# A change to a kernel

A Trainium2 kernel in raw Bass. Each change is traced through the code before it is run; then its result is given, and at the end why.

## The inputs

From the reference program:

~~~python
kernel_name = 'mk_flamingo_gated_d1_seqx_r4_c8a348'
~~~

The reference program's inputs, by name, type and shape:

~~~text
x: float32 [4, 512, 256]
ctx_1024: float32 [4, 512, 256]
g_xattn: float32 [1]
g_ffn: float32 [1]
L0_xattn_wq: float32 [1024, 256]
L0_xattn_wk: float32 [1024, 256]
L0_xattn_wv: float32 [1024, 256]
L0_xattn_wo: float32 [256, 1024]
L0_ffn_shared_up: float32 [2, 128, 256]
L0_ffn_shared_down: float32 [2, 256, 128]
L0_ffn_routed_up: float32 [16, 128, 256]
L0_ffn_routed_down: float32 [16, 256, 128]
L0_ffn_router_w: float32 [16, 256]
~~~

## The kernel

This version passes the check below.

~~~python
from contextlib import ExitStack
import numpy as np
from concourse import mybir
F32 = mybir.dt.float32
F32R = mybir.dt.float32r
ALU = mybir.AluOpType
ACT = mybir.ActivationFunctionType
AX_X = mybir.AxisListType.X
P = 128
B, L, D = 4, 512, 256
H, DH, W = 16, 64, 64
HALF = DH // 2
ROPE_BASE = 10000.0
KC = D // P
TT = L // P
G = 4
GD = G * DH
GROUPS = H // G
UNITS = B * GROUPS
CHUNKS = UNITS * G
NS, NR, TOPK = 2, 16, 4
NE = NS + NR
SENT = 8 - TOPK
EPS = 1e-5
SCALE = float(DH) ** -0.5
MASKED = -1e30
PIECE = KC * D
WPIECES = 4 * GROUPS
RAW = 4
def products(stationary, moving):
    (sh, sl), (mh, ml) = stationary, moving
    return ((sh, mh), (sh, ml), (sl, mh))
def build(nc, x_d, ctx_d, gx_d, gf_d, w_d, e_d, rw_d, cos_d, sin_d, mask_d, ident_d, out_d):
    with ExitStack() as ctx:
        def sb(name, shape, dt=F32):
            return ctx.enter_context(nc.sbuf_tensor(name, shape, dt))
        def sem(name):
            return ctx.enter_context(nc.semaphore(name))
        x = sb("x", [P, B, TT, D])
        wh = sb("wh", [P, NE, PIECE], F32R)
        wl = sb("wl", [P, NE, PIECE], F32R)
        raw = sb("raw", [P, RAW, PIECE])
        xTh = [sb(f"xTh{i}", [P, KC, L], F32R) for i in range(2)]
        xTl = [sb(f"xTl{i}", [P, KC, L], F32R) for i in range(2)]
        craw = sb("craw", [P, KC, L])
        cos = sb("cos", [P, L])
        sin = sb("sin", [P, 2, L])
        mask = sb("mask", [P, 2, P])
        ident = sb("ident", [P, P])
        xn = sb("xn", [P, TT, D])
        stats = sb("stats", [P, TT, 6])
        mv = sb("mv", [P, TT, 2])
        vare = sb("vare", [P, TT])
        rstd = sb("rstd", [P, TT])
        mhalf = sb("mhalf", [P, TT])
        gates_in = sb("gates_in", [P, 2])
        tg = sb("tg", [P, 2])
        rw = sb("rw", [P, KC, NR])
        rwh = sb("rwh", [P, KC, NR], F32R)
        rwl = sb("rwl", [P, KC, NR], F32R)
        sizes = dict(rot1=(2, 2, L), rot2=(2, 2, L), qT=(2, 2, L), kT=(2, 2, W + L),
                     v_al=(2, TT, GD), v_sh=(2, TT, GD))
        arena = sb("arena", [P, sum(int(np.prod(s)) for s in sizes.values())])
        cuts, at = {}, 0
        for name, (a, b, c) in sizes.items():
            cuts[name] = arena[:, at:at + a * b * c].rearrange("p (a b c) -> p a b c", a=a, b=b)
            at += a * b * c
        rot1, rot2 = cuts["rot1"], cuts["rot2"]
        qT, kT = cuts["qT"], cuts["kT"]
        v_al, v_sh = cuts["v_al"], cuts["v_sh"]
        gate_bc = arena[:, 0:NR * L].rearrange("p (e n) -> p e n", e=NR)
        sneg = sb("sneg", [P, 2, TT, P])
        prob = sb("prob", [P, 3, TT, P])
        pT = sb("pT", [P, 4, TT, P])
        nmax = sb("nmax", [P, 4, TT])
        rsum = sb("rsum", [P, 4, TT])
        rinv = sb("rinv", [P, 2, TT])
        oTh = sb("oTh", [P, 2, L], F32R)
        oTl = sb("oTl", [P, 2, L], F32R)
        act_g = sneg[:, :, :, :].rearrange("p a t c -> p a (t c)")
        act_f = prob[:, :, :, :].rearrange("p a t c -> p a (t c)")
        lmax = sb("lmax", [P, TT])
        lex = sb("lex", [P, TT, NR])
        lexp = sb("lexp", [P, TT, NR])
        lsum = sb("lsum", [P, TT])
        linv = sb("linv", [P, TT])
        pr = sb("pr", [P, TT, NR + SENT])
        top = sb("top", [P, TT, 8])
        rep = sb("rep", [P, TT, NR + SENT])
        gate = sb("gate", [P, TT, NR])
        gT = craw[0:NR, 0, :]
        gT_d = nc.dram_tensor("gate_scratch", (B, NR, L), F32).ap()
        ring = [ctx.enter_context(nc.psum_tensor(f"ring{i}", [P, 2, L], F32)) for i in range(2)]
        psS = [ctx.enter_context(nc.psum_tensor(f"psS{i}", [P, TT, P], F32)) for i in range(2)]
        psT = ctx.enter_context(nc.psum_tensor("psT", [P, TT, P], F32))
        psO = ctx.enter_context(nc.psum_tensor("psO", [P, L], F32))
        in_x = [sem(f"in_x{b}") for b in range(B)]
        in_ctx = sem("in_ctx")
        in_raw = [sem(f"in_raw{i}") for i in range(RAW)]
        in_ident, in_rope = sem("in_ident"), sem("in_rope")
        in_const = sem("in_const")
        pool_init = sem("pool_init")
        w_hi = sem("w_hi")
        w_lo_v = sem("w_lo_v")
        w_lo_p = sem("w_lo_p")
        rw_hi, rw_lo = sem("rw_hi"), sem("rw_lo")
        c_hi, c_lo = sem("c_hi"), sem("c_lo")
        tg_done = sem("tg_done")
        ln_stat = sem("ln_stat")
        ln_rstd = sem("ln_rstd")
        ln_norm = sem("ln_norm")
        xT_pe, xT_hi, xT_lo = sem("xT_pe"), sem("xT_hi"), sem("xT_lo")
        qk_pe = [sem("q_pe"), sem("k_pe")]
        qk_mul = [sem("q_mul"), sem("k_mul")]
        qk_add = [sem("q_add"), sem("k_add")]
        q_in = [sem(f"q_in{i}") for i in range(2)]
        k_in = [sem(f"k_in{i}") for i in range(2)]
        v_pe, v_out = sem("v_pe"), sem("v_out")
        v_in = [sem(f"v_in{i}") for i in range(2)]
        s_pe, s_max, s_exp = sem("s_pe"), sem("s_max"), sem("s_exp")
        s_inv, s_norm = sem("s_inv"), sem("s_norm")
        p_pe, p_out = sem("p_pe"), sem("p_out")
        oT_pe, oT_hi, oT_lo = sem("oT_pe"), sem("oT_hi"), sem("oT_lo")
        y_pe, y_out = sem("y_pe"), sem("y_out")
        dve_link, pool_link = sem("dve_link"), sem("pool_link")
        r_pe, r_sub, r_exp, r_gate = sem("r_pe"), sem("r_sub"), sem("r_exp"), sem("r_gate")
        gT_pe, gT_out, gT_dram = sem("gT_pe"), sem("gT_out"), sem("gT_dram")
        gate_in = [sem(f"gate_in{i}") for i in range(NR)]
        up_pe, f_gelu, f_mul = sem("up_pe"), sem("f_gelu"), sem("f_mul")
        f_hi, f_lo, down_pe = sem("f_hi"), sem("f_lo"), sem("down_pe")
        z_out, out_done = sem("z_out"), sem("out_done")
        def slot(i):
            return i if i < NE else i - NE
        def expert_piece(e):
            return WPIECES + e
        prologue = [("ctx", 0), ("w", 0), ("w", 1), ("stat", 0), ("norm", 0), ("k", 0), ("w", 2),
                    ("xT", 0), ("v", 0), ("q", 0), ("w", 3), ("w", 4), ("w", 5), ("k", 1), ("v", 1),
                    ("w", 6), ("w", 7)]
        steps = []
        for c in range(CHUNKS + 4):
            u, k = divmod(c, 4)
            b, g = divmod(u, GROUPS)
            jobs = []
            if k == 0 and u + 1 < UNITS:
                jobs.append(("q", u + 1))
            if k == 1 and 1 <= u and u + 1 < UNITS:
                jobs.append(("k", u + 1))
            if k == 1 and g == 2 and b + 1 < B:
                jobs.append(("xT", b + 1))
            if k == 2 and 1 <= u and u + 1 < UNITS:
                jobs.append(("v", u + 1))
            if k == 3 and u >= 1:
                jobs.append(("y", u - 1))
            if k == 3 and g == 2 and b + 1 < B:
                jobs.append(("ctx", b + 1))
            if u < 2 and k >= 2:
                jobs += [("w", 8 + 4 * u + 2 * (k - 2)), ("w", 9 + 4 * u + 2 * (k - 2))]
            if k == 3 and g == 1 and b + 1 < B:
                jobs.append(("stat", b + 1))
            if k == 0 and g == 2 and b + 1 < B:
                jobs.append(("norm", b + 1))
            jobs += {(UNITS - 3, 1): [("stat", B)], (UNITS - 3, 3): [("norm", B)],
                     (UNITS - 2, 1): [("xT", B)], (UNITS - 2, 2): [("r", 0)],
                     (UNITS - 1, 0): [("gT", 0)]}.get((u, k), [])
            if (u, k) == (UNITS - 4, 0):
                jobs += [("w", expert_piece(e)) for e in range(NS)]
            if k == 0 and u >= UNITS - 2:
                first = NS + 4 * (u - (UNITS - 2))
                jobs += [("w", expert_piece(e)) for e in range(first, first + 4)]
            steps.append((c, jobs))
        attended = {2 * p + 4: p for p in range(CHUNKS // 2)}
        experts = [(b, e) for b in range(B) for e in range(NE)]
        N = len(experts)
        after = {n: [] for n in range(N + 2)}
        after[0] += [("w", expert_piece(e)) for e in range(NE - 4, NE)]
        for b in range(B - 1):
            for e, kind in ((1, "stat"), (2, "norm"), (4, "xT"), (7, "r"), (10, "gT")):
                after[b * NE + e].append((kind, b + 1 + (B if kind in ("stat", "norm", "xT") else 0)))
        for b in range(B):
            after[b * NE + NE + 1].append(("z", b))
        in_ring = ("xT", "q", "k", "v", "y", "r", "gT")
        jobs_a = [j for jobs in [prologue] + [jobs for _, jobs in steps] for j in jobs]
        ring_jobs = [j for j in jobs_a if j[0] in in_ring]
        ring_at = {j: n for n, j in enumerate(ring_jobs)}
        def banks(job):
            if job in ring_at:
                r = ring[ring_at[job] % 2]
                return [r[:, 0, :], r[:, 1, :]]
            return [psT[:, :, :].rearrange("p t c -> p (t c)"),
                    psO[:, :]]
        def both_banks(job):
            return ring[ring_at[job] % 2]
        def released(job):
            kind, n = job
            return {"xT": (xT_lo, n + 1), "q": (qk_mul[0], n + 1), "k": (qk_mul[1], n + 1),
                    "v": (v_out, n + 1), "y": (y_out, n + 1),
                    "r": (r_sub, n + 1), "gT": (gT_out, n + 1)}[kind]
        def fillings(u):
            return u // 2 + 1
        def side(j):
            return 0 if j < B else (j - B) % 2
        def wait_w_lo(eng, i):
            if i < 3:
                eng.wait_ge(w_lo_v, i + 1)
            else:
                eng.wait_ge(w_lo_p, i - 2)
        def wait_slot_free(eng, i):
            if i >= NE:
                g, m = divmod(slot(i), 4)
                eng.wait_ge(y_pe if m == 3 else v_pe, (B - 1) * GROUPS + g + 1)
        consts = 16 * 4
        block = ctx.enter_context(nc.Block())
        @block.sync
        def _(sp):
            def load_piece(i):
                if i >= RAW:
                    sp.wait_ge(w_hi, i - RAW + 1)
                    wait_w_lo(sp, i - RAW)
                src = w_d[i] if i < WPIECES else e_d[i - WPIECES]
                sp.dma_start(raw[:, i % RAW, :], src).then_inc(in_raw[i % RAW], 16)
            def load_ctx(b):
                if b:
                    sp.wait_ge(c_lo, b)
                sp.dma_start(craw[:, :, :], ctx_d[b]).then_inc(in_ctx, 16)
            def lay_heads(u, is_k):
                sp.wait_ge(qk_add[is_k], u + 1)
                if u >= 2:
                    sp.wait_ge(s_pe, G * (u - 1))
                if is_k and u < 2:
                    sp.wait_ge(pool_init, 1)
                for h in range(G):
                    for half in range(2):
                        row = (h % 2) * DH + half * HALF
                        dst = (kT[row:row + HALF, u % 2, h // 2, W:W + L] if is_k
                               else qT[row:row + HALF, u % 2, h // 2, :])
                        sp.dma_start(dst, rot1[h * HALF:(h + 1) * HALF, int(is_k), half, :]
                                     ).then_inc((k_in if is_k else q_in)[u % 2], 16)
            def shift_values(u):
                sp.wait_ge(v_out, u + 1)
                sp.dma_start(v_sh[W:P, u % 2, :, :], v_al[0:W, u % 2, :, :]).then_inc(v_in[u % 2], 16)
                sp.dma_start(v_sh[0:W, u % 2, 1:TT, :],
                             v_al[W:P, u % 2, 0:TT - 1, :]).then_inc(v_in[u % 2], 16)
            def spread_gates(b):
                sp.wait_ge(gT_out, b + 1)
                sp.dma_start(gT_d[b], gT).then_inc(gT_dram, 16)
                sp.wait_ge(gT_dram, 16 * (b + 1))
                for r in range(NR):
                    if b:
                        sp.wait_ge(f_mul, (b - 1) * NR + r + 1)
                    elif r == 0:
                        sp.wait_ge(s_pe, CHUNKS)
                    sp.dma_start(gate_bc[:, r, :],
                                 gT_d[b, r].partition_broadcast(P)).then_inc(gate_in[r], 16)
            load_ctx(0)
            sp.dma_start(x[:, 0, :, :], x_d[0]).then_inc(in_x[0], 16)
            load_piece(0)
            sp.dma_start(ident[:, :], ident_d).then_inc(in_ident, 16)
            load_piece(1)
            load_piece(2)
            sp.dma_start(cos[:, :], cos_d).then_inc(in_rope, 16)
            sp.dma_start(sin[:, :, :], sin_d).then_inc(in_rope, 16)
            load_piece(3)
            for dst, src in ((mask[:, :, :], mask_d), (rw[:, :, :], rw_d),
                             (gates_in[:, 0:1], gx_d.partition_broadcast(P)),
                             (gates_in[:, 1:2], gf_d.partition_broadcast(P))):
                sp.dma_start(dst, src).then_inc(in_const, 16)
            for b in range(1, B):
                sp.dma_start(x[:, b, :, :], x_d[b]).then_inc(in_x[b], 16)
            def store(b):
                sp.wait_ge(z_out, b + 1)
                sp.dma_start(out_d[b], x[:, b, :, :]).then_inc(out_done, 16)
            def do(job):
                kind, n = job
                if kind == "w" and n + RAW < WPIECES + NE:
                    load_piece(n + RAW)
                elif kind == "ctx" and n + 1 < B:
                    load_ctx(n + 1)
                elif kind in "qk":
                    lay_heads(n, kind == "k")
                elif kind == "v":
                    shift_values(n)
                elif kind == "gT":
                    spread_gates(n)
                elif kind == "z":
                    store(n)
            for job in jobs_a + [j for n in range(N + 2) for j in after[n]]:
                do(job)
            sp.wait_ge(out_done, 16 * B)
        @block.gpsimd
        def _(pool):
            links = [0]
            def link(ins):
                links[0] += 1
                ins.then_inc(pool_link, 1)
                pool.wait_ge(pool_link, links[0])
            pool.memset(kT[:, :, :, 0:W], 0.0)
            pool.memset(v_sh[0:W, :, 0, :], 0.0)
            pool.memset(pr[:, :, NR:], -1.0)
            pool.memset(mhalf[:, :], -0.5).then_inc(pool_init, 1)
            pool.wait_ge(pool_init, 1)
            def do(job):
                kind, n = job
                if kind == "w" and n >= 3:
                    pool.wait_ge(w_hi, n + 1)
                    pool.tensor_tensor(wl[:, slot(n), :], raw[:, n % RAW, :],
                                       wh[:, slot(n), :].bitcast(F32),
                                       ALU.subtract).then_inc(w_lo_p, 1)
                elif kind == "ctx" and n:
                    pool.wait_ge(c_hi, n + 1)
                    pool.tensor_tensor(xTl[1][:, :, :], craw[:, :, :], xTh[1][:, :, :].bitcast(F32),
                                       ALU.subtract).then_inc(c_lo, 1)
                elif kind in "qk":
                    i = "qk".index(kind)
                    pool.wait_ge(qk_mul[i], n + 1)
                    pool.tensor_tensor(rot1[:, i, :, :], rot1[:, i, :, :], rot2[:, i, :, :],
                                       ALU.add).then_inc(qk_add[i], 1)
                elif kind == "stat":
                    pool.wait_ge(ln_stat, n + 1)
                    link(pool.tensor_scalar(vare[:, :], mv[:, :, 1], EPS, None, ALU.add))
                    pool.tensor_tensor(rstd[:, :], vare[:, :], mhalf[:, :],
                                       ALU.pow).then_inc(ln_rstd, 1)
            for job in jobs_a + [j for n in range(N + 2) for j in after[n]]:
                do(job)
        @block.scalar
        def _(act):
            def round_bank_pair(dst, job, ready, done):
                act.wait_ge(ready, job[1] + 1)
                two = banks(job)
                if job in ring_at:
                    act.activation(dst[:, :, :], both_banks(job)[:, :, :], ACT.Copy).then_inc(done, 1)
                else:
                    act.activation(dst[:, 0, :], two[0], ACT.Copy)
                    act.activation(dst[:, 1, :], two[1], ACT.Copy).then_inc(done, 1)
            def do(job):
                kind, n = job
                if kind == "w":
                    act.wait_ge(in_raw[n % RAW], 16 * (n // RAW + 1))
                    wait_slot_free(act, n)
                    act.activation(wh[:, slot(n), :], raw[:, n % RAW, :], ACT.Copy).then_inc(w_hi, 1)
                elif kind == "ctx":
                    act.wait_ge(in_ctx, 16 * (n + 1))
                    if n:
                        act.wait_ge(v_pe, GROUPS * n)
                    act.activation(xTh[1][:, :, :], craw[:, :, :], ACT.Copy).then_inc(c_hi, 1)
                elif kind == "xT":
                    round_bank_pair(xTh[side(n)], job, xT_pe, xT_hi)
                elif kind == "v":
                    act.wait_ge(v_pe, n + 1)
                    if n >= 2:
                        act.wait_ge(oT_pe, 2 * (n - 1))
                        act.wait_ge(v_in[n % 2], 32 * (fillings(n) - 1))
                    act.activation(v_al[:, n % 2, :, :].rearrange("p t d -> p (t d)"),
                                   both_banks(job)[:, :, :].rearrange("p a n -> p (a n)"),
                                   ACT.Copy).then_inc(v_out, 1)
                elif kind == "r":
                    act.wait_ge(r_sub, n + 1)
                    act.activation(lexp[:, :, :], lex[:, :, :], ACT.Exp).then_inc(r_exp, 1)
            def softmax_numerator(c):
                act.wait_ge(s_max, c + 1)
                if c >= 3:
                    act.wait_ge(p_pe, c - 2)
                for t in range(TT):
                    last = act.activation(prob[:, c % 3, t, :], sneg[:, c % 2, t, :], ACT.Exp,
                                          bias=nmax[:, c % 4, t:t + 1], scale=-1.0,
                                          accum_out=rsum[:, c % 4, t:t + 1])
                last.then_inc(s_exp, 1)
            def copy_transposed(c):
                act.wait_ge(p_pe, c + 1)
                if c >= 4:
                    act.wait_ge(oT_pe, c // 2 - 1)
                act.activation(pT[:, c % 4, :, :], psT[:, :, :], ACT.Copy).then_inc(p_out, 1)
            def round_att(p):
                act.wait_ge(oT_pe, p + 1)
                if p >= 2:
                    act.wait_ge(y_pe, p // 2)
                act.activation(oTh[:, p % 2, :], psO[:, :], ACT.Copy).then_inc(oT_hi, 1)
            for job in prologue:
                do(job)
            act.wait_ge(in_const, consts)
            act.activation(tg[:, :], gates_in[:, :], ACT.Tanh).then_inc(tg_done, 1)
            act.activation(rwh[:, :, :], rw[:, :, :], ACT.Copy).then_inc(rw_hi, 1)
            for c, jobs in steps:
                if 3 <= c <= CHUNKS + 2:
                    copy_transposed(c - 3)
                if c < CHUNKS:
                    softmax_numerator(c)
                if c in attended:
                    round_att(attended[c])
                for job in jobs:
                    do(job)
            def gelu(n):
                act.wait_ge(up_pe, n + 1)
                if n >= 2:
                    act.wait_ge(f_lo, n - 1)
                act.activation(act_g[:, n % 2, :], ring[(n // 2) % 2][:, n % 2, :],
                               ACT.Gelu).then_inc(f_gelu, 1)
            def round_gated(n):
                b, e = experts[n]
                if e < NS:
                    act.wait_ge(f_gelu, n + 1)
                else:
                    act.wait_ge(f_mul, b * NR + e - NS + 1)
                if n < 2:
                    act.wait_ge(y_pe, UNITS)
                else:
                    act.wait_ge(down_pe, n - 1)
                src = act_g if e < NS else act_f
                act.activation(oTh[:, n % 2, :], src[:, n % 2, :], ACT.Copy).then_inc(f_hi, 1)
            for n in range(N + 2):
                if n < N:
                    gelu(n)
                if 1 <= n <= N:
                    round_gated(n - 1)
                for job in after[n]:
                    do(job)
        @block.vector
        def _(dve):
            links = [0]
            def link(ins):
                links[0] += 1
                ins.then_inc(dve_link, 1)
                dve.wait_ge(dve_link, links[0])
            def rest_bank_pair(dst, hi, job, hi_done, done):
                dve.wait_ge(hi_done, job[1] + 1)
                two = banks(job)
                if job in ring_at:
                    dve.tensor_tensor(dst[:, :, :], both_banks(job)[:, :, :], hi[:, :, :].bitcast(F32),
                                      ALU.subtract).then_inc(done, 1)
                else:
                    dve.tensor_tensor(dst[:, 0, :], two[0], hi[:, 0, :].bitcast(F32), ALU.subtract)
                    dve.tensor_tensor(dst[:, 1, :], two[1], hi[:, 1, :].bitcast(F32),
                                      ALU.subtract).then_inc(done, 1)
            def statistics(j):
                b = j % B
                if j < B:
                    dve.wait_ge(in_x[b], 16)
                else:
                    dve.wait_ge(y_out, GROUPS * (b + 1))
                for t in range(TT):
                    last = dve.bn_stats(stats[:, t, :], x[:, b, t, :])
                link(last)
                for t in range(TT):
                    last = dve.bn_aggr(mv[:, t, :], stats[:, t, :])
                last.then_inc(ln_stat, 1)
            def normalise(j):
                dve.wait_ge(ln_rstd, j + 1)
                if j:
                    dve.wait_ge(xT_pe, j)
                for t in range(TT):
                    last = dve.tensor_scalar(xn[:, t, :], x[:, j % B, t, :], mv[:, t, 0:1],
                                             rstd[:, t:t + 1], ALU.subtract, ALU.mult)
                last.then_inc(ln_norm, 1)
            def rotate(job):
                kind, u = job
                i = "qk".index(kind)
                dve.wait_ge(qk_pe[i], u + 1)
                if u == 0:
                    dve.wait_ge(in_rope, 32)
                else:
                    dve.wait_ge((k_in if kind == "k" else q_in)[(u - 1) % 2],
                                16 * 2 * G * fillings(u - 1))
                both = both_banks(job)
                dve.tensor_tensor(rot1[:, i, :, :], both[:, :, :],
                                  cos[:, :].unsqueeze(1).to_broadcast([P, 2, L]), ALU.mult)
                dve.tensor_tensor(rot2[:, i, :, :], both[:, ::-1, :], sin[:, :, :],
                                  ALU.mult).then_inc(qk_mul[i], 1)
            def router(b):
                job = ("r", b)
                logits = banks(job)[0][:, 0:TT * NR].rearrange("p (t e) -> p t e", t=TT)
                dve.wait_ge(r_pe, b + 1)
                link(dve.tensor_reduce(lmax[:, :], logits, AX_X, ALU.max))
                dve.tensor_tensor(lex[:, :, :], logits,
                                  lmax[:, :].unsqueeze(2).to_broadcast([P, TT, NR]),
                                  ALU.subtract).then_inc(r_sub, 1)
                dve.wait_ge(r_exp, b + 1)
                link(dve.tensor_reduce(lsum[:, :], lexp[:, :, :], AX_X, ALU.add))
                link(dve.reciprocal(linv[:, :], lsum[:, :]))
                if b == 0:
                    dve.wait_ge(pool_init, 1)
                link(dve.tensor_tensor(pr[:, :, 0:NR], lexp[:, :, :],
                                       linv[:, :].unsqueeze(2).to_broadcast([P, TT, NR]), ALU.mult))
                for t in range(TT):
                    last = dve.max(top[:, t, :], pr[:, t, 0:NR])
                link(last)
                link(dve.memset(top[:, :, TOPK:8], -1.0))
                for t in range(TT):
                    last = dve.match_replace(rep[:, t, :], top[:, t, :], pr[:, t, :], -2.0)
                link(last)
                if b:
                    dve.wait_ge(gT_pe, b)
                dve.scalar_tensor_tensor(gate[:, :, :], rep[:, :, 0:NR], -1.5, pr[:, :, 0:NR],
                                         ALU.is_lt, ALU.mult).then_inc(r_gate, 1)
            def do(job):
                kind, n = job
                if kind == "w" and n < 3:
                    dve.wait_ge(w_hi, n + 1)
                    dve.tensor_tensor(wl[:, slot(n), :], raw[:, n % RAW, :],
                                      wh[:, slot(n), :].bitcast(F32), ALU.subtract
                                      ).then_inc(w_lo_v, 1)
                elif kind == "ctx" and n == 0:
                    dve.wait_ge(c_hi, 1)
                    dve.tensor_tensor(xTl[1][:, :, :], craw[:, :, :], xTh[1][:, :, :].bitcast(F32),
                                      ALU.subtract).then_inc(c_lo, 1)
                elif kind == "stat":
                    statistics(n)
                elif kind == "norm":
                    normalise(n)
                elif kind == "xT":
                    rest_bank_pair(xTl[side(n)], xTh[side(n)], job, xT_hi, xT_lo)
                elif kind in "qk":
                    rotate(job)
                elif kind == "y":
                    b = n // GROUPS
                    dve.wait_ge(y_pe, n + 1)
                    if n:
                        dve.wait_ge(y_out, n)
                    else:
                        dve.wait_ge(tg_done, 1)
                    dve.scalar_tensor_tensor(x[:, b, :, :].rearrange("p t d -> p (t d)"),
                                             both_banks(job)[:, :, :].rearrange("p a n -> p (a n)"),
                                             tg[:, 0:1], x[:, b, :, :].rearrange("p t d -> p (t d)"),
                                             ALU.mult, ALU.add).then_inc(y_out, 1)
                elif kind == "r":
                    router(n)
                elif kind == "gT":
                    dve.wait_ge(gT_pe, n + 1)
                    if n:
                        dve.wait_ge(gT_dram, 16 * n)
                    dve.tensor_copy(gT, banks(job)[0][0:NR, :]).then_inc(gT_out, 1)
                elif kind == "z":
                    dve.wait_ge(down_pe, NE * (n + 1))
                    for i in range(2):
                        last = dve.scalar_tensor_tensor(
                            x[:, n, 2 * i:2 * i + 2, :].rearrange("p t d -> p (t d)"),
                            psS[i][:, :, :].rearrange("p t c -> p (t c)"), tg[:, 1:2],
                            x[:, n, 2 * i:2 * i + 2, :].rearrange("p t d -> p (t d)"),
                            ALU.mult, ALU.add)
                    last.then_inc(z_out, 1)
            def score_max(c):
                dve.wait_ge(s_pe, c + 1)
                if c == 0:
                    dve.wait_ge(in_const, consts)
                if c >= 2:
                    dve.wait_ge(s_exp, c - 1)
                for t in range(TT):
                    last = dve.tensor_tensor_reduce(sneg[:, c % 2, t, :], psS[c % 2][:, t, :],
                                                    mask[:, min(t, 1), :], -SCALE, -MASKED * 1e3,
                                                    ALU.add, ALU.min, nmax[:, c % 4, t:t + 1])
                last.then_inc(s_max, 1)
            def divide(c):
                dve.wait_ge(s_exp, c + 1)
                if c:
                    dve.wait_ge(s_norm, c)
                dve.reciprocal(rinv[:, c % 2, :], rsum[:, c % 4, :]).then_inc(s_inv, 1)
                dve.wait_ge(s_inv, c + 1)
                dve.tensor_tensor(prob[:, c % 3, :, :], prob[:, c % 3, :, :],
                                  rinv[:, c % 2, :].unsqueeze(2).to_broadcast([P, TT, P]),
                                  ALU.mult).then_inc(s_norm, 1)
            def rest_att(p):
                dve.wait_ge(oT_hi, p + 1)
                dve.tensor_tensor(oTl[:, p % 2, :], psO[:, :], oTh[:, p % 2, :].bitcast(F32),
                                  ALU.subtract).then_inc(oT_lo, 1)
            for job in prologue:
                do(job)
            dve.wait_ge(rw_hi, 1)
            dve.tensor_tensor(rwl[:, :, :], rw[:, :, :], rwh[:, :, :].bitcast(F32),
                              ALU.subtract).then_inc(rw_lo, 1)
            for c, jobs in steps:
                if c < CHUNKS:
                    score_max(c)
                if 1 <= c <= CHUNKS:
                    divide(c - 1)
                if c in attended:
                    rest_att(attended[c])
                for job in jobs:
                    do(job)
            def gated(n):
                b, e = experts[n]
                r = e - NS
                dve.wait_ge(f_gelu, n + 1)
                dve.wait_ge(gate_in[r], 16 * (b + 1))
                dve.wait_ge(f_hi, n - 1)
                dve.tensor_tensor(act_f[:, n % 2, :], act_g[:, n % 2, :], gate_bc[:, r, :],
                                  ALU.mult).then_inc(f_mul, 1)
            def rest_gated(n):
                b, e = experts[n]
                dve.wait_ge(f_hi, n + 1)
                src = act_g if e < NS else act_f
                dve.tensor_tensor(oTl[:, n % 2, :], src[:, n % 2, :], oTh[:, n % 2, :].bitcast(F32),
                                  ALU.subtract).then_inc(f_lo, 1)
            for n in range(N + 2):
                if n < N and experts[n][1] >= NS:
                    gated(n)
                if 1 <= n <= N:
                    rest_gated(n - 1)
                for job in after[n]:
                    do(job)
        @block.tensor
        def _(pe):
            def product(out, stationary, moving, start=True, stop=True, check=False):
                n = len(stationary)
                for i, (s, m) in enumerate(zip(stationary, moving)):
                    for j, (a, b) in enumerate(products(s, m)):
                        last = pe.matmul(out, a, b, start=start and i == 0 and j == 0,
                                         stop=stop and i == n - 1 and j == 2,
                                         skip_group_check=check)
                return last
            def weights(i):
                pe.wait_ge(w_hi, i + 1)
                wait_w_lo(pe, i)
            def cols(i, a, n):
                return wh[:, slot(i), a:a + n], wl[:, slot(i), a:a + n]
            def claim(job):
                if job in ring_at:
                    if ring_at[job] >= 2:
                        pe.wait_ge(*released(ring_jobs[ring_at[job] - 2]))
                elif job[0] == "xT":
                    pe.wait_ge(p_out, CHUNKS)
                    pe.wait_ge(oT_lo, CHUNKS // 2)
                    if job[1] > B + 1:
                        pe.wait_ge(gT_out, job[1] - B)
                elif job[0] == "r":
                    pe.wait_ge(xT_lo, B + job[1] + 1)
                elif job[0] == "gT":
                    pe.wait_ge(r_sub, job[1] + 1)
            def do(job):
                kind, n = job
                if kind not in in_ring:
                    return
                claim(job)
                two = banks(job)
                if kind == "xT":
                    if n == 0:
                        pe.wait_ge(in_ident, 16)
                    pe.wait_ge(ln_norm, n + 1)
                    for kc in range(KC):
                        for t in range(TT):
                            last = pe.transpose(two[kc][:, t * P:(t + 1) * P],
                                                xn[:, t, kc * P:(kc + 1) * P], ident[:, :])
                    last.then_inc(xT_pe, 1)
                elif kind in "qk":
                    b, g = divmod(n, GROUPS)
                    i = 4 * g + (0 if kind == "k" else 2)
                    weights(i)
                    if kind == "q":
                        pe.wait_ge(xT_lo, b + 1)
                    else:
                        pe.wait_ge(c_lo, b + 1)
                    X = 0 if kind == "q" else 1
                    for half in range(2):
                        last = product(two[half], [cols(i, kc * D + half * P, P) for kc in range(KC)],
                                       [(xTh[X][:, kc, :], xTl[X][:, kc, :]) for kc in range(KC)])
                    last.then_inc(qk_pe["qk".index(kind)], 1)
                elif kind == "v":
                    b, g = divmod(n, GROUPS)
                    i = 4 * g + 1
                    weights(i)
                    pe.wait_ge(c_lo, b + 1)
                    for t in range(TT):
                        last = product(two[t // 2][:, (t % 2) * GD:(t % 2 + 1) * GD],
                                       [(xTh[1][:, kc, t * P:(t + 1) * P],
                                         xTl[1][:, kc, t * P:(t + 1) * P]) for kc in range(KC)],
                                       [cols(i, kc * D, D) for kc in range(KC)])
                    last.then_inc(v_pe, 1)
                elif kind == "y":
                    i = 4 * (n % GROUPS) + 3
                    weights(i)
                    pe.wait_ge(oT_lo, 2 * (n + 1))
                    for t in range(TT):
                        last = product(two[t // 2][:, (t % 2) * D:(t % 2 + 1) * D],
                                       [(oTh[:, j, t * P:(t + 1) * P], oTl[:, j, t * P:(t + 1) * P])
                                        for j in range(2)],
                                       [cols(i, j * D, D) for j in range(2)])
                    last.then_inc(y_pe, 1)
                elif kind == "r":
                    pe.wait_ge(rw_lo, 1)
                    pe.wait_ge(xT_lo, B + n + 1)
                    X = side(B + n)
                    for t in range(TT):
                        last = product(two[0][:, t * NR:(t + 1) * NR],
                                       [(xTh[X][:, kc, t * P:(t + 1) * P],
                                         xTl[X][:, kc, t * P:(t + 1) * P]) for kc in range(KC)],
                                       [(rwh[:, kc, :], rwl[:, kc, :]) for kc in range(KC)])
                    last.then_inc(r_pe, 1)
                elif kind == "gT":
                    pe.wait_ge(r_gate, n + 1)
                    for t in range(TT):
                        last = pe.transpose(two[0][0:NR, t * P:(t + 1) * P], gate[:, t, :], ident[:, :])
                    last.then_inc(gT_pe, 1)
            def scores(c):
                u, h = divmod(c, G)
                rows = slice((h % 2) * DH, (h % 2) * DH + DH)
                if h == 0:
                    pe.wait_ge(q_in[u % 2], 16 * 2 * G * fillings(u))
                    pe.wait_ge(k_in[u % 2], 16 * 2 * G * fillings(u))
                if c >= 2:
                    pe.wait_ge(s_max, c - 1)
                for blk in range(L // W):
                    t, e = divmod(blk, 2)
                    last = pe.matmul(psS[c % 2][e * W:(e + 1) * W, t, :],
                                     qT[rows, u % 2, h // 2, blk * W:(blk + 1) * W],
                                     kT[rows, u % 2, h // 2, blk * W:(blk + 2) * W],
                                     start=True, stop=True)
                last.then_inc(s_pe, 1)
            def transpose_probs(c):
                pe.wait_ge(s_norm, c + 1)
                if c:
                    pe.wait_ge(p_out, c)
                for t in range(TT):
                    last = pe.transpose(psT[:, t, :], prob[:, c % 3, t, :], ident[:, :])
                last.then_inc(p_pe, 1)
            def values(p):
                u, pair = divmod(p, 2)
                pe.wait_ge(p_out, 2 * p + 2)
                if pair == 0:
                    pe.wait_ge(v_out, u + 1)
                    pe.wait_ge(v_in[u % 2], 32 * fillings(u))
                if p:
                    pe.wait_ge(oT_lo, p)
                else:
                    pe.wait_ge(pool_init, 1)
                for blk in range(L // W):
                    t, e = divmod(blk, 2)
                    v = v_al if e else v_sh
                    for h in range(2):
                        head = 2 * pair + h
                        last = pe.matmul(psO[h * DH:(h + 1) * DH, blk * W:(blk + 1) * W],
                                         v[:, u % 2, t, head * DH:(head + 1) * DH],
                                         pT[:, (2 * p + h) % 4, t, e * W:(e + 1) * W],
                                         start=True, stop=True)
                last.then_inc(oT_pe, 1)
            for job in prologue:
                do(job)
            for c, jobs in steps:
                if c < CHUNKS:
                    scores(c)
                if c in attended:
                    values(attended[c])
                for job in jobs:
                    do(job)
                if 2 <= c <= CHUNKS + 1:
                    transpose_probs(c - 2)
            def up(n):
                b, e = experts[n]
                i = expert_piece(e)
                if b == 0:
                    weights(i)
                if n < 4:
                    pe.wait_ge(*released(ring_jobs[-1]))
                    pe.wait_ge(*released(ring_jobs[-2]))
                else:
                    pe.wait_ge(f_gelu, n - 3)
                if e == 0:
                    pe.wait_ge(xT_lo, B + b + 1)
                X = side(B + b)
                product(ring[(n // 2) % 2][:, n % 2, :], [cols(i, kc * P, P) for kc in range(KC)],
                        [(xTh[X][:, kc, :], xTl[X][:, kc, :]) for kc in range(KC)]
                        ).then_inc(up_pe, 1)
            def down(n):
                b, e = experts[n]
                i = expert_piece(e)
                pe.wait_ge(f_lo, n + 1)
                if e == 0:
                    if b:
                        pe.wait_ge(z_out, b)
                    else:
                        pe.wait_ge(s_max, CHUNKS)
                for t in range(TT):
                    last = product(psS[t // 2][:, 2 * (t % 2):2 * (t % 2) + 2, :].rearrange("p a c -> p (a c)"),
                                   [(oTh[:, n % 2, t * P:(t + 1) * P], oTl[:, n % 2, t * P:(t + 1) * P])],
                                   [cols(i, D, D)], start=(e == 0 and t % 2 == 0), stop=(e == NE - 1),
                                   check=True)
                last.then_inc(down_pe, 1)
            for n in range(N + 2):
                if n < N:
                    up(n)
                if n >= 2:
                    down(n - 2)
                for job in after[n]:
                    do(job)
_OUT = ((B, L, D), "float32")
def tables():
    freqs = (1.0 / np.float32(ROPE_BASE) ** (np.arange(0, DH, 2, dtype=np.float32) / np.float32(DH)))
    ang = np.arange(L, dtype=np.float32)[:, None] * freqs.astype(np.float32)[None, :]
    cos, sin = (np.ascontiguousarray(np.tile(f(ang).astype(np.float32).T, (G, 1))) for f in (np.cos, np.sin))
    r = np.arange(P)[:, None] % W
    c = np.arange(P)[None, :]
    seen = np.where(c < W, c >= r, c - W <= r)
    first = seen & ~((np.arange(P)[:, None] < W) & (c < W))
    mask = np.stack([np.where(m, 0.0, MASKED) for m in (first, seen)], 1).astype(np.float32)
    return cos, np.ascontiguousarray(np.stack([-sin, sin], 1)), mask, np.eye(P, dtype=np.float32)
def kernel(x, ctx_1024, g_xattn, g_ffn, L0_xattn_wq, L0_xattn_wk, L0_xattn_wv, L0_xattn_wo,
           L0_ffn_shared_up, L0_ffn_shared_down, L0_ffn_routed_up, L0_ffn_routed_down,
           L0_ffn_router_w):
    import concourse.bacc as bacc
    from concourse.bass_utils import run_bass_kernel_spmd
    def a(v):
        return np.asarray(v)
    xt = a(x).reshape(B, TT, P, D).transpose(0, 2, 1, 3)
    ct = a(ctx_1024).reshape(B, L, KC, P).transpose(0, 3, 2, 1)
    wq, wk = (a(w).reshape(GROUPS, G, HALF, 2, KC, P).transpose(0, 5, 4, 3, 1, 2).reshape(GROUPS, P, PIECE)
              for w in (L0_xattn_wq, L0_xattn_wk))
    wv = a(L0_xattn_wv).reshape(GROUPS, GD, KC, P).transpose(0, 3, 2, 1).reshape(GROUPS, P, PIECE)
    wo = a(L0_xattn_wo).reshape(D, GROUPS, 2, P).transpose(1, 3, 2, 0).reshape(GROUPS, P, PIECE)
    w = np.stack([wk, wv, wq, wo], 1).reshape(WPIECES, P, PIECE)
    up = np.concatenate([a(L0_ffn_shared_up), a(L0_ffn_routed_up)]).reshape(NE, P, KC, P)
    up = up.transpose(0, 3, 2, 1).reshape(NE, P, D)
    down = np.concatenate([a(L0_ffn_shared_down), a(L0_ffn_routed_down)]).transpose(0, 2, 1)
    e = np.concatenate([up, down], 2)
    rw = a(L0_ffn_router_w).reshape(NR, KC, P).transpose(2, 1, 0)
    cos, sin, mask, ident = tables()
    arrays = dict(x=xt, ctx=ct, gx=a(g_xattn), gf=a(g_ffn), w=w, e=e, rw=rw, cos=cos, sin=sin,
                  mask=mask, ident=ident)
    arrays = {f"in_{k}": np.ascontiguousarray(v) for k, v in arrays.items()}
    nc = bacc.Bacc("TRN2", target_bir_lowering=False, num_devices=1)
    args = [nc.dram_tensor(k, v.shape, F32, kind="ExternalInput").ap() for k, v in arrays.items()]
    args.append(nc.dram_tensor("out", (B, P, TT, D), F32, kind="ExternalOutput").ap())
    build(nc, *args)
    got = run_bass_kernel_spmd(nc, [arrays], core_ids=[0]).results[0]["out"]
    return np.asarray(got).reshape(B, P, TT, D).transpose(0, 2, 1, 3).reshape(B, L, D)
~~~

## The check

Each version is built for the chip and then run in the instruction-level simulator with its race detector on. The run must end, and the outputs must be finite and agree with the reference within bounds. A version can fail by a data race, a semaphore race, a deadlock, NaN or inf, wrong values, a read of memory that it has not written, or a refusal by the build. The simulator fills memory that was never written with NaN and refuses most reads of bytes that still belong to an earlier tile.

## Change 1, to the kernel above

~~~diff
--- before.py
+++ after.py
@@ -9,7 +9,7 @@
 P = 128
 B, L, D = 4, 512, 256
 H, DH, W = 16, 64, 64
-HALF = DH // 2
+QUAD = 32
 ROPE_BASE = 10000.0
 KC = D // P
 TT = L // P
@@ -44,7 +44,7 @@
         xTl = [sb(f"xTl{i}", [P, KC, L], F32R) for i in range(2)]
         craw = sb("craw", [P, KC, L])
         cos = sb("cos", [P, L])
-        sin = sb("sin", [P, 2, L])
+        sin = sb("sin", [P, L])
         mask = sb("mask", [P, 2, P])
         ident = sb("ident", [P, P])
         xn = sb("xn", [P, TT, D])
@@ -58,14 +58,14 @@
         rw = sb("rw", [P, KC, NR])
         rwh = sb("rwh", [P, KC, NR], F32R)
         rwl = sb("rwl", [P, KC, NR], F32R)
-        sizes = dict(rot1=(2, 2, L), rot2=(2, 2, L), qT=(2, 2, L), kT=(2, 2, W + L),
+        sizes = dict(swap=(2, 2, L), qT=(2, 2, L), kT=(2, 2, W + L), spare=(1, 2, 896),
                      v_al=(2, TT, GD), v_sh=(2, TT, GD))
         arena = sb("arena", [P, sum(int(np.prod(s)) for s in sizes.values())])
         cuts, at = {}, 0
         for name, (a, b, c) in sizes.items():
             cuts[name] = arena[:, at:at + a * b * c].rearrange("p (a b c) -> p a b c", a=a, b=b)
             at += a * b * c
-        rot1, rot2 = cuts["rot1"], cuts["rot2"]
+        swap = cuts["swap"]
         qT, kT = cuts["qT"], cuts["kT"]
         v_al, v_sh = cuts["v_al"], cuts["v_sh"]
         gate_bc = arena[:, 0:NR * L].rearrange("p (e n) -> p e n", e=NR)
@@ -111,10 +111,9 @@
         ln_norm = sem("ln_norm")
         xT_pe, xT_hi, xT_lo = sem("xT_pe"), sem("xT_hi"), sem("xT_lo")
         qk_pe = [sem("q_pe"), sem("k_pe")]
+        qk_swap = [sem("q_swap"), sem("k_swap")]
         qk_mul = [sem("q_mul"), sem("k_mul")]
-        qk_add = [sem("q_add"), sem("k_add")]
-        q_in = [sem(f"q_in{i}") for i in range(2)]
-        k_in = [sem(f"k_in{i}") for i in range(2)]
+        qk_rot = [sem("q_rot"), sem("k_rot")]
         v_pe, v_out = sem("v_pe"), sem("v_out")
         v_in = [sem(f"v_in{i}") for i in range(2)]
         s_pe, s_max, s_exp = sem("s_pe"), sem("s_max"), sem("s_exp")
@@ -222,19 +221,6 @@
                 if b:
                     sp.wait_ge(c_lo, b)
                 sp.dma_start(craw[:, :, :], ctx_d[b]).then_inc(in_ctx, 16)
-            def lay_heads(u, is_k):
-                sp.wait_ge(qk_add[is_k], u + 1)
-                if u >= 2:
-                    sp.wait_ge(s_pe, G * (u - 1))
-                if is_k and u < 2:
-                    sp.wait_ge(pool_init, 1)
-                for h in range(G):
-                    for half in range(2):
-                        row = (h % 2) * DH + half * HALF
-                        dst = (kT[row:row + HALF, u % 2, h // 2, W:W + L] if is_k
-                               else qT[row:row + HALF, u % 2, h // 2, :])
-                        sp.dma_start(dst, rot1[h * HALF:(h + 1) * HALF, int(is_k), half, :]
-                                     ).then_inc((k_in if is_k else q_in)[u % 2], 16)
             def shift_values(u):
                 sp.wait_ge(v_out, u + 1)
                 sp.dma_start(v_sh[W:P, u % 2, :, :], v_al[0:W, u % 2, :, :]).then_inc(v_in[u % 2], 16)
@@ -258,7 +244,7 @@
             load_piece(1)
             load_piece(2)
             sp.dma_start(cos[:, :], cos_d).then_inc(in_rope, 16)
-            sp.dma_start(sin[:, :, :], sin_d).then_inc(in_rope, 16)
+            sp.dma_start(sin[:, :], sin_d).then_inc(in_rope, 16)
             load_piece(3)
             for dst, src in ((mask[:, :, :], mask_d), (rw[:, :, :], rw_d),
                              (gates_in[:, 0:1], gx_d.partition_broadcast(P)),
@@ -275,8 +261,6 @@
                     load_piece(n + RAW)
                 elif kind == "ctx" and n + 1 < B:
                     load_ctx(n + 1)
-                elif kind in "qk":
-                    lay_heads(n, kind == "k")
                 elif kind == "v":
                     shift_values(n)
                 elif kind == "gT":
@@ -311,9 +295,14 @@
                                        ALU.subtract).then_inc(c_lo, 1)
                 elif kind in "qk":
                     i = "qk".index(kind)
+                    dst = qT[:, n % 2, :, :] if kind == "q" else kT[:, n % 2, :, W:]
+                    if n == 0:
+                        pool.wait_ge(in_rope, 32)
+                    pool.wait_ge(qk_swap[i], n + 1)
+                    link(pool.tensor_tensor(swap[:, i, :, :], swap[:, i, :, :],
+                                            sin[:, :].unsqueeze(1).to_broadcast([P, 2, L]), ALU.mult))
                     pool.wait_ge(qk_mul[i], n + 1)
-                    pool.tensor_tensor(rot1[:, i, :, :], rot1[:, i, :, :], rot2[:, i, :, :],
-                                       ALU.add).then_inc(qk_add[i], 1)
+                    pool.tensor_tensor(dst, dst, swap[:, i, :, :], ALU.add).then_inc(qk_rot[i], 1)
                 elif kind == "stat":
                     pool.wait_ge(ln_stat, n + 1)
                     link(pool.tensor_scalar(vare[:, :], mv[:, :, 1], EPS, None, ALU.add))
@@ -454,15 +443,18 @@
                 kind, u = job
                 i = "qk".index(kind)
                 dve.wait_ge(qk_pe[i], u + 1)
+                if u:
+                    dve.wait_ge(qk_rot[i], u)
+                dve.stream_shuffle(swap[:, i, :, :], both_banks(job)[:, :, :],
+                                   [(lane + QUAD // 2) % QUAD for lane in range(QUAD)]
+                                   ).then_inc(qk_swap[i], 1)
                 if u == 0:
                     dve.wait_ge(in_rope, 32)
-                else:
-                    dve.wait_ge((k_in if kind == "k" else q_in)[(u - 1) % 2],
-                                16 * 2 * G * fillings(u - 1))
-                both = both_banks(job)
-                dve.tensor_tensor(rot1[:, i, :, :], both[:, :, :],
-                                  cos[:, :].unsqueeze(1).to_broadcast([P, 2, L]), ALU.mult)
-                dve.tensor_tensor(rot2[:, i, :, :], both[:, ::-1, :], sin[:, :, :],
+                if u >= 2:
+                    dve.wait_ge(s_pe, G * (u - 1))
+                dst = qT[:, u % 2, :, :] if kind == "q" else kT[:, u % 2, :, W:]
+                dve.tensor_tensor(dst, both_banks(job)[:, :, :],
+                                  cos[:, :].unsqueeze(1).to_broadcast([P, 2, L]),
                                   ALU.mult).then_inc(qk_mul[i], 1)
             def router(b):
                 job = ("r", b)
@@ -691,8 +683,8 @@
                 u, h = divmod(c, G)
                 rows = slice((h % 2) * DH, (h % 2) * DH + DH)
                 if h == 0:
-                    pe.wait_ge(q_in[u % 2], 16 * 2 * G * fillings(u))
-                    pe.wait_ge(k_in[u % 2], 16 * 2 * G * fillings(u))
+                    pe.wait_ge(qk_rot[0], u + 1)
+                    pe.wait_ge(qk_rot[1], u + 1)
                 if c >= 2:
                     pe.wait_ge(s_max, c - 1)
                 for blk in range(L // W):
@@ -782,13 +774,16 @@
 def tables():
     freqs = (1.0 / np.float32(ROPE_BASE) ** (np.arange(0, DH, 2, dtype=np.float32) / np.float32(DH)))
     ang = np.arange(L, dtype=np.float32)[:, None] * freqs.astype(np.float32)[None, :]
-    cos, sin = (np.ascontiguousarray(np.tile(f(ang).astype(np.float32).T, (G, 1))) for f in (np.cos, np.sin))
+    row = np.arange(P)
+    ang = ang[:, row % DH // QUAD * (QUAD // 2) + row % (QUAD // 2)].T
+    cos = np.ascontiguousarray(np.cos(ang).astype(np.float32))
+    sin = np.sin(ang).astype(np.float32) * np.where(row % QUAD < QUAD // 2, -1, 1).astype(np.float32)[:, None]
     r = np.arange(P)[:, None] % W
     c = np.arange(P)[None, :]
     seen = np.where(c < W, c >= r, c - W <= r)
     first = seen & ~((np.arange(P)[:, None] < W) & (c < W))
     mask = np.stack([np.where(m, 0.0, MASKED) for m in (first, seen)], 1).astype(np.float32)
-    return cos, np.ascontiguousarray(np.stack([-sin, sin], 1)), mask, np.eye(P, dtype=np.float32)
+    return cos, np.ascontiguousarray(sin), mask, np.eye(P, dtype=np.float32)
 def kernel(x, ctx_1024, g_xattn, g_ffn, L0_xattn_wq, L0_xattn_wk, L0_xattn_wv, L0_xattn_wo,
            L0_ffn_shared_up, L0_ffn_shared_down, L0_ffn_routed_up, L0_ffn_routed_down,
            L0_ffn_router_w):
@@ -798,7 +793,8 @@
         return np.asarray(v)
     xt = a(x).reshape(B, TT, P, D).transpose(0, 2, 1, 3)
     ct = a(ctx_1024).reshape(B, L, KC, P).transpose(0, 3, 2, 1)
-    wq, wk = (a(w).reshape(GROUPS, G, HALF, 2, KC, P).transpose(0, 5, 4, 3, 1, 2).reshape(GROUPS, P, PIECE)
+    wq, wk = (a(w).reshape(GROUPS, 2, 2, DH // QUAD, QUAD // 2, 2, KC, P)
+              .transpose(0, 7, 6, 1, 2, 3, 5, 4).reshape(GROUPS, P, PIECE)
               for w in (L0_xattn_wq, L0_xattn_wk))
     wv = a(L0_xattn_wv).reshape(GROUPS, GD, KC, P).transpose(0, 3, 2, 1).reshape(GROUPS, P, PIECE)
     wo = a(L0_xattn_wo).reshape(D, GROUPS, 2, P).transpose(1, 3, 2, 0).reshape(GROUPS, P, PIECE)
~~~

### Trace

1. The hunks in order:
- `HALF` goes and `QUAD = 32` comes.
- `sin` shrinks from [P, 2, L] to [P, L].
- The arena loses `rot1` and `rot2`, and gains `swap` and `spare`.
- Semaphores `qk_add`, `q_in`, `k_in` go; `qk_swap` and `qk_rot` come.
- `lay_heads` and its DMAs go from the sync stream, and the `sin` load loses a dimension.
- Pool multiplies `swap` by `sin`, then adds it into `qT` or `kT`.
- DVE shuffles the ring pair into `swap`, and writes the cosine product straight into `qT` or `kT`.
- `scores` waits on `qk_rot`.
- `tables()` and the wq/wk column order are rewritten.

2. Column order. The axes after reshape are group, a (2), b (2), quad (2), i (16), parity (2), KC, P. The transpose (0,7,6,1,2,3,5,4) gives group, P, KC, a, b, quad, parity, i. A column inside one kc is a*128 + b*64 + quad*32 + parity*16 + i, with head = 2a+b and frequency = 16*quad + i. PE's `cols(i, kc * D + half * P, P)` therefore puts a = half in bank `half`. Partition (h%2)*64 is where head h starts, in half h//2. `scores` takes `rows = slice((h % 2) * DH, ...)` and index `h // 2`, so they agree. q and k share the permutation, so the dot product is unaffected by it.

3. Tables. Row 37 is quad 1, parity 0, i = 5. The index is 37%64//32*16 + 37%16 = 16+5 = 21, which is 16*1+5. Row 53 has parity 1, index 16+5 = 21. The sign is -1 for row%32 < 16. Even parity gets x_e*cos - x_o*sin and odd gets x_o*cos + x_e*sin, which is the old [-sin, sin] rule. Shapes: `ang` [512, 32] indexed by 128 rows and transposed is [128, 512], matching `sin[:, :]` and `cos[:, :]`.

4. Is the shuffle mask right in either direction of reading? It is (lane+16)%32: 0↔16, 15↔31. It is its own inverse, so source-or-destination convention does not matter. Lanes stay inside their 32-partition quadrant, which swaps parity exactly.

5. Is the shuffle operand legal? The source is PSUM fp32 [128, 2, 512], the output SBUF fp32 of the same shape. The Trainium skill's VectorE perf-mode table lists STREAM_SHUFFLE with a PSUM operand at 1×, so such an operand is admitted. Its limit of 32 active partitions concerns free routing between quadrants, which this mask does not use. Whether the builder takes a three-dimensional pattern is not printed. A remaining doubt, not a finding.

6. Other operands. The DVE product has one PSUM input and `cos` from SBUF. Both Pool operations use SBUF only. In-place `dst, dst, swap` reads and writes the same element positions. `kT[:, u % 2, :, W:]` is [P, 2, 512], equal to the other shapes.

7. Arena. swap 2048, qT 2048, kT 2*2*576 = 2304, spare 1792: the sum is 8192 = NR*L. `gate_bc` ends exactly where `v_al` begins. The total is 12288 against 12544 before, so space falls. May gate DMAs overwrite live swap, qT or kT? `spread_gates(0)` waits `s_pe` at CHUNKS before r = 0. The last unit's scores waited `qk_rot` 16 on both sides, so Pool's last swap reads precede it. Later r values follow in queue order.

8. First trip, k0.
- PE raises `k_pe` to 1.
- DVE has no `qk_rot` wait for u = 0; it shuffles and raises `k_swap` to 1, then waits `in_rope` 32 and writes kT slot 0, raising `k_mul` to 1.
- Pool waits `in_rope` 32 and `k_swap` 1. It multiplies by `sin` under `link`, which waits its own completion, so its RAW on `swap` is closed. It then waits `k_mul` 1, adds, and raises `k_rot` to 1.

9. The removed `if is_k and u < 2: sp.wait_ge(pool_init, 1)`: who now orders the memset of `kT[:, :, :, 0:W]` before use? Pool itself executes `pool.wait_ge(pool_init, 1)` before any job, and PE reads only after `qk_rot`, which Pool raises. One core finishes earlier memsets before the last one, so `pool_init` covers all of them. DVE's write is to disjoint columns; it also follows `normalise(0)`, whose `ln_rstd` comes from Pool after `pool_init`. Even a range-wide comparison finds order.

10. Middle trip, q5, issued at c = 16 (u = 4, k = 0). DVE waits `q_rot` ≥ 5: Pool's add for unit 4 is done, so swap[:, 0] is free. It then waits `s_pe` ≥ 16: chunks 0–15, units 0–3, are scored. Slot 1 was last read by unit 3, chunks 12–15. Safe. The same holds for k5 at c = 17 with `k_rot` 5. Last trip, q15 at c = 56: `s_pe` ≥ 56 covers unit 13. Safe.

11. Does moving the `s_pe` wait onto DVE make a cycle? At c = 4u PE has issued scores through 4u before the job q(u+1), and DVE needs only 4u completed. Chunk 4u-1 needs `s_max` 4u-2, from a `score_max` earlier in DVE's own stream. `scores(4u)` needs `qk_rot` u+1, made from the rotations of the previous unit's steps. Nothing there follows this wait.

12. Pool's order is k0, w's, q0, w3–w5, k1. Its wait on `qk_swap` precedes `qk_mul` in the DVE order, and DVE does not wait on Pool between the two. Piece 5 needs `w_hi` and `w_lo` of piece 1, from DVE, early. k1's `qk_rot[1]` ≥ 1 comes from Pool's k0, already past. No cycle.

13. Ring release. `released` for q and k is still `qk_mul`. The shuffle reads the same banks but precedes the product on DVE. The Trainium skill states VectorE is strict FIFO, with the next op started only as the pipe drains, so the product's completion covers the shuffle's read. PE cannot refill early.

14. Waits lost from the sync queue. `load_piece` has `w_hi` and `w_lo`; `load_ctx` has `c_lo`; `shift_values` has `v_out`, behind which ACT waited `oT_pe`. None leaned on `lay_heads`. `HALF`, `rot1`, `q_in` have no surviving use; `fillings` still serves `v_in`.

15. Semaphores. `qk_swap` and `qk_mul` are raised only by DVE, `qk_rot` only by Pool, one each per job in order. `in_rope` is waited for its full total of 32. No wait can be met by a wrong increment.

16. Weighing. No fault is found. The riskiest new access is DVE overwriting `qT`/`kT` directly while PE may still score; `dve.wait_ge(s_pe, G * (u - 1))` closes it, with `qk_rot` closing the swap reuse. The residual risk is a builder rule about the PSUM shuffle. The forecast is that it passes.

Verdict before the run: it passes the check (chance of passing: 88 in 100).

### Result

The version passed the check.

## Why change 1 passed

A near version failed with a data race:

~~~text
RaceCondition: Single-core race (core 0)
READ(sin) without proper synchronization with prior op WRITE(sin) that updates in_rope to 32, but this READ only waited on in_rope >= 0. The prior op is SDMA packets on HWDGE queue of SP (qSPDynamicHW) engines 0,1,2,3,4,5,6,7,8,9,10,11,12,13,14,15 (#7 on engine 0).
Prior Instruction I-59 :  SP DMACopy out=[dt.float32@sin_set:[[512, 128], [1, 512]]] in=[dt.float32@in_sin_set:[[512, 128], [1, 512]]] queue=qSPDynamicHW mode=Copy oob_is_err=True cce_op=AluOpType.bypass single_packet=False ant_dge_precooked=True  update:S[in_rope]+=16
[cut]
~~~

From that version to this one:

~~~diff
--- before.py
+++ after.py
@@ -297,4 +297,6 @@
                     i = "qk".index(kind)
                     dst = qT[:, n % 2, :, :] if kind == "q" else kT[:, n % 2, :, W:]
+                    if n == 0:
+                        pool.wait_ge(in_rope, 32)
                     pool.wait_ge(qk_swap[i], n + 1)
                     link(pool.tensor_tensor(swap[:, i, :, :], swap[:, i, :, :],
~~~

The change moves a reader of `sin` to another engine. Before, only DVE used `sin`, behind its own `dve.wait_ge(in_rope, 32)`. Now Pool multiplies `swap` by `sin[:, :]`.

The signal Pool takes from DVE is too early to stand in for the load. In `rotate`, the shuffle raises `qk_swap[i]` before DVE reaches its `in_rope` wait. Thus for k0 `pool.wait_ge(qk_swap[i], n + 1)` says that `swap` is filled, not that `sin` is loaded. `qk_mul[i]` does come after DVE's wait, but Pool waits for it only after the multiplication.

What orders the read is `if n == 0: pool.wait_ge(in_rope, 32)`: two loads, `cos` and `sin`, of 16 each. Pool's stream is in order, so the waits on its first jobs cover later units.

The near version differs only in lacking those two lines. Its message names the pair: READ(sin) that "only waited on in_rope >= 0" against I-59, the SP DMACopy into `sin`. The printed part of the message does not name the reader, but Pool's `sin` operand is the only one in the code. The rule that a read must wait for the DMA's full completion count comes from the message and the Trainium skill's DMA page.

DVE's new overwrites of `swap` and of `qT`/`kT` hold by `dve.wait_ge(qk_rot[i], u)` and `dve.wait_ge(s_pe, G * (u - 1))`.

The trace in hindsight. The forecast was right. Steps 8 and 15 decided it: they record Pool's `in_rope` 32, though step 16 ranked the `qT`/`kT` overwrite as riskier, and step 8 gives the order, `k_swap` raised before DVE's own `in_rope` wait, without saying what follows from it.

Step 11, "made from the rotations of the previous unit's steps": q0, k0 and k1 are in the prologue.

Step 12, "k0, w's, q0": Pool does no piece there; `w` 2 lies between, and Pool takes only `n >= 3`. `stat` 0 comes before k0. The same step's "`w_hi` and `w_lo` of piece 1, from DVE": only `w_lo_v` is raised by DVE; ACT raises `w_hi`.

Step 13, "with the next op started only as the pipe drains": the VectorE page says a next op that is not held starts earlier.

Step 5's doubt about the builder taking the three-dimensional PSUM shuffle is settled for the build; a run on the chip is not run.

To carry over. When a DMA-loaded table gains a reader on another engine, check that this engine waits for the full load itself, or on a signal raised after such a wait; a handoff raised before the producer's own wait does not cover it.
